# A change to a kernel

A Trainium2 kernel in raw Bass. Each change is traced through the code before it is run; then its result is given, and at the end why.

## The inputs

The reference program's inputs, by name, type and shape:

~~~text
x: float32 [32, 128, 128]
ctx_768: float32 [32, 128, 96]
mask_BxS_bk0: bool [32, 128]
L0_xattn_Wq: float32 [128, 128]
L0_xattn_Wkv: float32 [256, 96]
L0_ffn_router_w: float32 [128, 8]
L0_ffn_router_b: float32 [8]
L0_ffn_w1: float32 [8, 128, 256]
L0_ffn_b1: float32 [8, 256]
L0_ffn_w2: float32 [8, 256, 128]
L0_ffn_b2: float32 [8, 128]
L1_xattn_w_q: float32 [128, 1024]
L1_xattn_w_k: float32 [96, 1024]
L1_xattn_w_v: float32 [96, 1024]
L1_xattn_w_out: float32 [1024, 128]
L1_xattn_b_out: float32 [128]
L1_ffn_w_router: float32 [16, 128]
L1_ffn_gate_up_proj: float32 [16, 128, 512]
L1_ffn_down_proj: float32 [16, 256, 128]
L1_ffn_w_gate: float32 [256, 128]
L1_ffn_w_up: float32 [256, 128]
L1_ffn_w_down: float32 [128, 256]
~~~

## The kernel

This version passes the check below. Parts that the changes do not touch are left out, as marked.

~~~python
import numpy as np
import concourse.bass as bass
from concourse import mybir
from contextlib import ExitStack
F32 = mybir.dt.float32
BF16 = mybir.dt.bfloat16
I32 = mybir.dt.int32
U8 = mybir.dt.uint8
ALU = mybir.AluOpType
ACT = mybir.ActivationFunctionType
AX = mybir.AxisListType
NB = 32
P = 128
DM = 128
DC = 96
NH = 16
QH = 4
NQ = NH // QH
D0, D1 = 8, 64
NCH = NH * D1 // P
E0, F0, CAP = 8, 256, 1280
E1, F1 = 16, 256
EPS = 1e-5
LAST = NB - 1
def need(eng, sem, value):
    if isinstance(value, int) and value <= 0:
        return
    eng.wait_ge(sem, value)
def over_batches(eng, body):
    for b in range(-2, 3):
        body((b + 1) // 2, b - 2 * ((b + 1) // 2))
    with eng.Fori(1, NB // 2 - 2) as i:
        body(i, 1)
        body(i, 2)
    for b in range(NB - 3, NB + 2):
        body((b - 1) // 2, 2 - b % 2)
def inside(b):
    return not isinstance(b, int) or 0 <= b <= LAST
FILLS = (
    ((("q", 1), ("k", 1)), (("v", 1),), (), (("xT", 2),)),
    ((("q0", 1), ("k0", 1)), (("q1", 1), ("k1", 1)), (("v0", 1), ("oT0", -1)), (("v1", 1), ("oT1", -1), ("xT", 2))),
)
def number_fills(layer):
    numbers = {}
    for b in range(-2, NB + 2):
        for step in FILLS[layer]:
            for name, ahead in step:
                if 0 <= b + ahead <= LAST:
                    numbers[b, name] = len(numbers)
    return numbers
NUMBERS = (number_fills(0), number_fills(1))
def fill_of(layer, i, off, name):
    if isinstance(i, int):
        f = NUMBERS[layer][2 * i + off, name]
        return f % 2, f // 2
    per = sum(len(step) for step in FILLS[layer])
    f = NUMBERS[layer][2 + off, name]
    return f % 2, f // 2 + per * (i - 1)
def fill0(i, off, name):
    return fill_of(0, i, off, name)
def fill1(i, off, name):
    return fill_of(1, i, off, name)
NT0, PER = E0 * CAP // (2 * P), CAP // (2 * P)
NT1 = NB + E1
ZROW = E0 * CAP
RING = 8
ZR = 4
R0, R1 = 5, 4
LAG0, LAG1 = R0 + 3, R1 + 3
def over_pairs(eng, body):
    for i in range(2):
        body(i, 0)
        body(i, 1)
    with eng.Fori(2, NB // 2) as i:
        body(i, 0)
        body(i, 1)
    body(NB // 2, 0)
    body(NB // 2, 1)
def over_tiles0(eng, body, drain=2):
    for j in range(2 * PER):
        body(0, j)
    with eng.Fori(1, E0 // 2) as i:
        for j in range(2 * PER):
            body(i, j)
    for j in range(drain):
        body(E0 // 2, j)
def over_tiles1(eng, body, drain=2):
    for i in range(2):
        for u in range(R1):
            body(i, u)
    with eng.Fori(2, NT1 // R1) as i:
        for u in range(R1):
            body(i, u)
    for u in range(drain):
        body(NT1 // R1 + u // R1, u % R1)
def within(t, n):
    return not isinstance(t, int) or 0 <= t < n
def build(nc, a, out, stage=9):
    ctx = ExitStack()
    with ctx:
        def sb(name, shape, dt=F32):
            return ctx.enter_context(nc.sbuf_tensor(name, shape, dt))
        def sem(name):
            return ctx.enter_context(nc.semaphore(name))
# ... lines 105 to 118 left out
        wv0 = sb("wv0", [DC, DM])
        wq1 = sb("wq1", [DM, NH * D1])
        wk1 = sb("wk1", [DC, NH * D1])
        wv1 = sb("wv1", [DC, NH * D1])
        wo1 = sb("wo1", [P, NCH, DM])
        bo1 = sb("bo1", [P, DM])
        xn = [sb(f"xn{p}", [P, DM]) for p in range(2)]
        xnT = [sb(f"xnT{p}", [DM, P]) for p in range(2)]
        ctxT = [sb(f"ctxT{p}", [DC, P]) for p in range(2)]
        qpads = sb("qpads", [P, 2 * NH, P])
        qpad = [qpads[:, p * NH:(p + 1) * NH, :] for p in range(2)]
        kTs = sb("kTs", [P, 2 * NCH, P])
        kT = [kTs[:, p * NCH:(p + 1) * NCH, :] for p in range(2)]
        qT = [sb(f"qT{p}", [P, P]) for p in range(2)]
        qpadb = [sb(f"qpadb{p}", [P, NH, P], BF16) for p in range(2)]
        kTb = [sb(f"kTb{p}", [P, NCH, P], BF16) for p in range(2)]
        va0 = [[sb(f"va0{p}{n}", [P, NH, D0 + 1], BF16) for n in "hl"] for p in range(2)]
        va1 = [[sb(f"va1{p}{n}", [P, NH, D1 + 1], BF16) for n in "hl"] for p in range(2)]
        cm = [sb(f"cm{p}", [P, QH], BF16) for p in range(2)]
        cT = [sb(f"cT{p}", [QH, P], BF16) for p in range(2)]
        pT = [sb(f"pT{p}", [P, QH, P]) for p in range(2)]
        ph = [sb(f"ph{g}", [P, QH, P], BF16) for g in range(NQ)]
        pl = [sb(f"pl{g}", [P, QH, P], BF16) for g in range(NQ)]
        rden = sb("rden", [P, QH])
        o0 = sb("o0", [P, NH, D0])
        o1s = sb("o1s", [P, 2 * NH, D1])
        o1 = [o1s[:, p * NH:(p + 1) * NH, :] for p in range(2)]
        oT = sb("oT", [P, NCH, P])
        ysum = sb("ysum", [P, DM])
        xna = qpads
        tri = sb("tri", [P, P], BF16)
        ones = sb("ones", [P, P], BF16)
        rw = [sb("rw0", [DM, E0]), sb("rw1", [DM, E1])]
        rb0 = sb("rb0", [P, E0])
        rev = sb("rev", [P, E1])
        base0 = sb("base0", [P, E0])
        k128 = sb("k128", [P, NB])
        tiota = sb("tiota", [1, NT1])
        reset = sb("reset", [P, E1, NB])
        RT = [P, E1, NB]
        lg, pr, wk, oh1, oh2, rk = [sb(n, RT) for n in ("lg", "pr", "wk", "oh1", "oh2", "rk")]
        selb = sb("selb", RT, BF16)
        triw = wk[:, 0:P // NB, :].rearrange("p e b -> p (e b)")
        selw = rk[0:QH, :, :].rearrange("p e b -> p (e b)").rearrange("p (h n) -> p h n", h=QH)
        v1, v2, v3, v4 = [sb(n, [P, NB]) for n in ("v1", "v2", "v3", "v4")]
        wt = [sb(f"wt{k}", [P, NB]) for k in range(2)]
# ... lines 165 to 181 left out
        gu = sb("gu", [DM, E1, 2 * F1])
        dn = sb("dn", [P, E1, 2, DM])
        hid = [sb(f"hid{p}", [P, F1]) for p in range(2)]
        wgu = sb("wgu", [DM, 2 * F1])
        wdn = sb("wdn", [P, 2, DM])
        buf0 = nc.dram_tensor("buf0", (ZROW, DM), F32, kind="Internal").ap()
        eo0 = nc.dram_tensor("eo0", (ZROW + P, DM), F32, kind="Internal").ap()
        buf1 = nc.dram_tensor("buf1", (NT1 * P, DM), F32, kind="Internal").ap()
        eo1 = nc.dram_tensor("eo1", (NT1 * P, DM), F32, kind="Internal").ap()
        bank = [ctx.enter_context(nc.psum_tensor(f"bank{n}", [P, 512], F32)) for n in range(7)]
        cbank = ctx.enter_context(nc.psum_tensor("cbank", [P, 1024], BF16))
        s_bank, st_bank, pj_bank, o_bank = bank[0:2], bank[2:4], bank[4:6], bank[6]
        loaded = sem("loaded")
        masked = sem("masked")
        stat_done = sem("stat_done")
        ln_step = sem("ln_step")
        rstd_done = sem("rstd_done")
        const_done = sem("const_done")
        stored = sem("stored")
        zeroed = sem("zeroed")
        zset = sem("zset")
        rt = sem("rt")
        exp_in, exp_out = sem("exp_in"), sem("exp_out")
        sel_ready, rank_ready = sem("sel_ready"), sem("rank_ready")
        slots_ready = sem("slots_ready")
# ... lines 207 to 234 left out
        class Layer:
            def __init__(self, n):
# ... lines 237 to 243 left out
                self.qpad_done = sem(f"qpad_done{n}")
                self.cast_done = sem(f"cast_done{n}")
                self.kcast_done = sem(f"kcast_done{n}")
                self.vh_done = sem(f"vh_done{n}")
                self.ph_done = sem(f"ph_done{n}")
                self.pl_done = sem(f"pl_done{n}")
                self.c_full = sem(f"c_full{n}")
                self.c_free = sem(f"c_free{n}")
                self.st_full = sem(f"st_full{n}")
                self.exp_done = sem(f"exp_done{n}")
                self.pv_full = sem(f"pv_full{n}")
                self.rden_done = sem(f"rden_done{n}")
                self.pv_free = sem(f"pv_free{n}")
                self.y_full = sem(f"y_full{n}")
                self.y_free = sem(f"y_free{n}")
                self.x_done = sem(f"x_done{n}")
        L0, L1 = Layer(0), Layer(1)
        NZERO = -(-ZROW // (ZR * P)) + -(-NT1 // ZR) + 1
        with nc.Block() as block:
            NLOAD = 16 * 28
            @block.sync
            def _(sp):
                sp.dma_start(x[:, :, :], a["x"]).then_inc(loaded, 16)
                for dst, name in ((ident, "ident"), (selw, "sel"), (hmask, "hmask"), (mask8, "mask"),
                                  (mhalf, "mhalf"), (wq0, "wq0"), (wk0, "wk0"), (wv0, "wv0"),
# ... lines 269 to 272 left out
                    sp.dma_start(dst[(slice(None),) * len(dst.shape)], a[name]).then_inc(loaded, 16)
                def attention(L, fill, lastv):
                    def body(i, off):
                        b = 2 * i + off
                        if isinstance(b, int) and b < -1 or not inside(b + 1):
                            return
                        at = (b + 1) * P
                        if not isinstance(at, int):
                            at = sp.snap(at)
                        if inside(b - 1):
                            bk, k = fill(i, off - 2, lastv)
                            need(sp, L.pj_full[bk], k + 1)
                        sp.dma_start(ctxT[(off + 1) % 2][:, :], a["ctxT"][:, bass.ds(at, P)])\
                            .then_inc(L.ctx_in[(off + 1) % 2], 16)
                    over_batches(sp, body)
# ... lines 288 to 325 left out
                    def body(i, u):
                        t, us = R1 * i + u, (u - LAG1) % R1
                        if within(t, NT1):
                            need(sp, M1.xt_full, t - R1 + 1)
                            sp.dma_start(xs[u][:, 0, :], buf1[bass.ds(t * P, P), :]).then_inc(M1.xs_in[u], 16)
                        if within(t - LAG1, NT1):
                            sp.wait_ge(M1.y_evac, t - LAG1 + 1)
                            sp.dma_start(eo1[bass.ds((t - LAG1) * P, P), :], ysb[us][:, 0, :]).then_inc(M1.y_out[us], 16)
                    over_tiles1(sp, body, LAG1)
                if stage == 0:
                    sp.wait_ge(L0.x_done, NB)
                elif stage == 1:
                    sp.wait_ge(g_used, 2 * NB)
                elif stage == 2:
                    sp.wait_ge(L1.x_done, NB)
                else:
                    sp.wait_ge(g_used, 3 * NB)
# ... lines 343 to 345 left out
            def _(pool):
                for p in range(2):
                    for part in range(2):
                        nc.gpsimd.memset(va0[p][part][:, :, D0:D0 + 1], 1.0 - part).then_inc(const_done, 1)
                        nc.gpsimd.memset(va1[p][part][:, :, D1:D1 + 1], 1.0 - part).then_inc(const_done, 1)
                pool.wait_ge(loaded, NLOAD)
# ... lines 352 to 359 left out
                    def step(ins):
                        steps[0] += 1
                        ins.then_inc(ln_step, 1)
                        pool.wait_ge(ln_step, 9 * (n - 1) + steps[0])
# ... lines 364 to 377 left out
                def attention(L, fill, layer):
                    def body(i, off):
                        b = 2 * i + off
                        for g in range(NQ):
                            Q = NQ * b + g
                            if inside(b):
                                pool.wait_ge(L.exp_done, Q + 1)
                                pool.wait_ge(L.ph_done, Q + 1)
                                need(pool, L.pv_full, Q - 3)
                                nc.gpsimd.tensor_tensor(pl[g][:, :, :], pT[g % 2][:, :, :], ph[g][:, :, :],
                                                        ALU.subtract).then_inc(L.pl_done, 1)
                    over_batches(pool, body)
                attention(L0, fill0, 0)
                def keep_tokens(M):
                    def body(i, u):
                        b = 2 * i + u
                        if within(b, NB):
                            pool.wait_ge(M.xr_ready, b + 1)
                            nc.gpsimd.tensor_copy(xna[:, b, :], xn[u][:, :]).then_inc(M.xr_copied, 1)
                    over_pairs(pool, body)
                def scatter(M, ks, buf, bound):
                    for b in range(NB):
                        for k in ks:
                            nc.gpsimd.indirect_dma_start(
                                out=buf[:, :], out_offset=bass.IndirectOffsetOnAxis(ap=slot[k][:, b:b + 1], axis=0),
                                in_=xna[:, b, :], in_offset=None, bounds_check=bound, oob_is_err=False)\
                                .then_inc(M.scattered, 16)
                def gather(n0, ks, src):
                    n = n0
                    for b in range(NB):
                        for k in ks:
                            if n >= RING:
                                pool.wait_ge(g_used, n - RING + 1)
                            nc.gpsimd.indirect_dma_start(
                                out=gb[n % RING][:, :], out_offset=None, in_=src[:, :],
                                in_offset=bass.IndirectOffsetOnAxis(ap=slot[k][:, b:b + 1], axis=0))\
                                .then_inc(g_in[n % RING], 16)
                            n += 1
# ... lines 416 to 441 left out
            def _(pe):
                pe.wait_ge(loaded, NLOAD)
                pe.wait_ge(const_done, 12)
                def shifted(Q, g, j, last):
                    return nc.tensor.matmul(st_bank[g % 2][:, j * P:(j + 1) * P], sel[:, j, :], cT[g % 2][:, :],
                                            start=False, stop=last)
                def attention(L, fill, layer):
                    D = (D0, D1)[layer]
                    va = (va0, va1)[layer]
                    def evacuated(i, off, name):
                        bk, k = fill(i, off, name)
                        pe.wait_ge(L.pj_free[bk], k + 1)
                    def project(i, off, name, ahead):
                        b, p = 2 * i + off + ahead, (off + ahead) % 2
                        if not inside(b):
                            return
                        bk, k = fill(i, off, name)
                        need(pe, L.pj_free[bk], k)
                        ps = pj_bank[bk]
                        what, half = name[0], int(name[-1] == "1")
                        if name == "xT":
                            pe.wait_ge(L.xn_ready, b + 1)
                            last = nc.tensor.transpose(ps[:, 0:P], xn[p][:, :], ident[:, :])
                        elif what == "o":
                            pe.wait_ge(L.pv_free, NQ * b + 2 * half + 2)
                            for c in range(4):
                                last = nc.tensor.transpose(ps[:, c * P:(c + 1) * P],
                                                           o1[p][:, 8 * half + 2 * c:8 * half + 2 * c + 2, :], ident[:, :])
                        else:
                            if name in ("q", "q0"):
                                evacuated(i, off - 1, "xT")
                            if name in ("k", "k0"):
                                pe.wait_ge(L.ctx_in[p], 16 * (i + (off + 1) // 2 + 1))
                            if layer == 0 and what == "v":
                                last = nc.tensor.matmul(ps[:, 0:P], ctxT[p][:, :], wv0[:, :], start=True, stop=True)
                            elif what == "v":
                                last = nc.tensor.matmul(ps[:, :], ctxT[p][:, :], wv1[:, 512 * half:512 * (half + 1)],
                                                        start=True, stop=True)
                            else:
                                w = ((wq0, wk0), (wq1, wk1))[layer][what == "k"]
                                rhs = xnT[p] if what == "q" else ctxT[p]
                                for c in range(4 if layer else 1):
                                    n = 4 * half + c
                                    last = nc.tensor.matmul(ps[:, c * P:(c + 1) * P], w[:, n * P:(n + 1) * P],
                                                            rhs[:, :], start=True, stop=True)
                        last.then_inc(L.pj_full[bk], 1)
                    def body(i, off):
                        b = 2 * i + off
                        p, pn = off % 2, (off + 1) % 2
                        for g in range(NQ):
                            Q = NQ * b + g
# ... lines 493 to 495 left out
                            st = st_bank[g % 2]
                            if inside(b):
                                need(pe, L.exp_done, Q - 1)
                                if layer == 0:
                                    need(pe, L.ph_done, Q - 1)
                                    nc.tensor.matmul(st[:, :], kT[p][:, 0, :], qpad[p][:, QH * g:QH * (g + 1), :],
                                                     start=True, stop=False)
                                else:
# ... lines 504 to 519 left out
                            ps_ = p if g < 2 else pn
                            if inside(bs):
                                if layer == 0:
                                    pe.wait_ge(L.cast_done, NQ * bs + gs + 1)
                                    if gs == 0:
                                        pe.wait_ge(L.kcast_done, bs + 1)
                                elif gs % 2 == 0:
                                    pe.wait_ge(L.cast_done, 4 * bs + gs + 2)
                                need(pe, L.max_done, Q + 1)
                                for j in range(QH):
                                    h = QH * gs + j
                                    last = nc.tensor.matmul(s_bank[g % 2][:, j * P:(j + 1) * P], qpadb[ps_][:, h, :],
                                                            kTb[ps_][:, h // 2 if layer else 0, :], start=True, stop=True)
                                last.then_inc(L.s_full, 1)
                            for name, ahead in fills[1:]:
                                project(i, off, name, ahead)
                            if layer == 1 and g == 0 and inside(b - 2):
                                evacuated(i, off - 1, "oT1")
                                pe.wait_ge(L.pv_free, NQ * (b - 1) + (2 if inside(b - 1) else 0))
                                for c in range(NCH):
                                    last = nc.tensor.matmul(o_bank[:, 0:DM], oT[:, c, :], wo1[:, c, :],
                                                            start=(c == 0), stop=(c == NCH - 1))
                                last.then_inc(L.y_full, 1)
                            bo, go = b + (g - 2) // NQ, (g - 2) % NQ
                            po = p if g > 1 else pn
                            if inside(bo):
                                pe.wait_ge(L.pl_done, Q - 1)
                                if go == 0:
                                    evacuated(i, off - 1, "v" if layer == 0 else "v1")
                                need(pe, L.pv_free, Q - 2)
                                if layer == 1 and g == 0:
                                    need(pe, L.y_free, b - 1)
                                for j in range(QH):
                                    for n, (pp, part) in enumerate(((ph, 0), (ph, 1), (pl, 0), (pl, 1))):
                                        last = nc.tensor.matmul(o_bank[:, j * (D + 1):(j + 1) * (D + 1)],
                                                                pp[go][:, j, :], va[po][part][:, QH * go + j, :],
                                                                start=(n == 0), stop=(n == 3))
                                last.then_inc(L.pv_full, 1)
                    over_batches(pe, body)
                attention(L0, fill0, 0)
                def route(M, n):
                    E = (E0, E1)[n]
                    def transposed(b, u):
                        pe.wait_ge(M.xr_ready, b + 1)
                        need(pe, M.t_evac, b - 1)
                        nc.tensor.transpose(pj_bank[u][:, 0:P], xn[u][:, :], ident[:, :]).then_inc(M.t_full, 1)
                    def logits(b, u):
                        pe.wait_ge(M.t_evac, b + 1)
                        if n == 1:
                            need(pe, M.sh_done, b - 1)
                            for c in range(4):
                                nc.tensor.matmul(s_bank[u][:, c * P:(c + 1) * P], wgu[:, c * P:(c + 1) * P],
                                                 xnT[u][:, :], start=True, stop=True)
                        nc.tensor.matmul(o_bank[:, bass.ds(b * E, E)], xnT[u][:, :], rw[n][:, :],
                                         start=True, stop=True).then_inc(M.lg_done, 1)
                    def shared(b, u):
                        pe.wait_ge(M.sh_done, b + 1)
                        need(pe, M.sy_done, b - 1)
                        for c in range(2):
                            last = nc.tensor.matmul(st_bank[u][:, 0:DM], hT[u][:, c, 0:P], wdn[:, c, :],
                                                    start=(c == 0), stop=(c == 1))
                        last.then_inc(M.sy_full, 1)
                    def body(i, u):
                        b = 2 * i + u
                        if within(b, NB):
                            transposed(b, u)
                        if within(b - 1, NB):
                            logits(b - 1, 1 - u)
                        if n == 1 and within(b - 2, NB):
                            shared(b - 2, u)
                    over_pairs(pe, body)
                def ranks(n):
                    cols = (E0, E1)[n] * NB
                    flat = selb[:, 0:(E0, E1)[n], :].rearrange("p e b -> p (e b)")
                    pe.wait_ge(sel_ready, n + 1)
                    nc.tensor.matmul(s_bank[0][:, 0:cols], tri[:, :], flat, start=True, stop=True)
                    nc.tensor.matmul(s_bank[1][:, 0:cols], ones[:, :], flat, start=True, stop=True)\
                        .then_inc(rank_ready, 1)
# ... lines 598 to 634 left out
                if stage >= 3:
# ... lines 636 to 640 left out
                    def expert_of(u):
                        return pe.snap((now[u] if u >= 0 else before[u + R1]), min_val=0, max_val=E1 - 1)
                    def body(i, u):
# ... lines 644 to 650 left out
                        if within(t, NT1):
                            pe.wait_ge(M1.xs_in[u], 16 * (i + 1))
                            need(pe, M1.xt_evac, t - 1)
                            nc.tensor.transpose(pj_bank[q][:, 0:P], xs[u][:, 0, :], ident[:, :]).then_inc(M1.xt_full, 1)
                        if within(t - 1, NT1):
                            e = expert_of(u - 1)
# ... lines 657 to 660 left out
                        if within(t - 2, NT1):
                            pe.wait_ge(M1.h_done, t - 1)
                            need(pe, M1.ht_evac, t - 3)
                            for f in range(2):
                                last = nc.tensor.transpose(st_bank[q][:, f * P:(f + 1) * P], hid[q][:, f * P:(f + 1) * P],
                                                           ident[:, :])
                            last.then_inc(M1.ht_full, 1)
                        if within(t - 3, NT1):
# ... lines 669 to 671 left out
                            for f in range(2):
                                last = nc.tensor.matmul(o_bank[:, 0:DM], hT[1 - q][:, f, 0:P],
                                                        dn[:, bass.ds(e, 1), f, :].squeeze(1),
                                                        start=(f == 0), stop=(f == 1))
# ... lines 676 to 678 left out
            def _(act):
                def attention(L, fill, layer):
                    D = (D0, D1)[layer]
                    def take(i, off, name, ahead):
                        b, p = 2 * i + off + ahead, (off + ahead) % 2
                        if not inside(b):
                            return
                        bk, k = fill(i, off, name)
                        act.wait_ge(L.pj_full[bk], k + 1)
                        ps, what, half = pj_bank[bk], name[0], int(name[-1] == "1")
                        if name == "xT":
                            if inside(b - 2):
                                bq, kq = fill(i, off - 1, ("q", "q1")[layer])
                                need(act, L.pj_full[bq], kq + 1)
                            nc.scalar.copy(xnT[p][:, :], ps[:, 0:P]).then_inc(L.pj_free[bk], 1)
                        elif name == "q":
                            need(act, L.qpad_done, NQ * (b - 1))
                            nc.scalar.copy(qT[p][:, :], ps[:, 0:P]).then_inc(L.pj_free[bk], 1)
                        elif what == "q":
                            need(act, L.st_full, NQ * (b - 1))
                            for r in range(2):
                                rows = slice(D1 * r, D1 * (r + 1))
                                dst = qpad[p][rows, :, :].rearrange("p (c r) n -> p c r n", r=2)
                                last = nc.scalar.copy(dst[:, 4 * half:4 * half + 4, r, :],
                                                      ps[rows, :].rearrange("p (c n) -> p c n", c=4))
                            last.then_inc(L.pj_free[bk], 1)
                        elif what == "k":
                            need(act, L.st_full, NQ * (b - 1))
                            n = 4 if layer else 1
                            nc.scalar.copy(kT[p][:, 4 * half:4 * half + n, :], ps[:, 0:n * P])\
                                .then_inc(L.pj_free[bk], 1)
                        elif what == "v":
                            need(act, L.pv_full, NQ * (b - 1))
                            n = NH // 2 if layer else NH
                            nc.scalar.copy((va0, va1)[layer][p][0][:, n * half:n * half + n, 0:D],
                                           ps[:, 0:n * D].rearrange("p (h d) -> p h d", d=D)).then_inc(L.vh_done, 1)
                        else:
                            need(act, L.y_full, b)
                            nc.scalar.copy(oT[:, 4 * half:4 * half + 4, :], ps[:, :]).then_inc(L.pj_free[bk], 1)
                    def body(i, off):
                        b = 2 * i + off
                        pn = (off + 1) % 2
                        for g in range(NQ):
                            Q = NQ * b + g
# ... lines 723 to 725 left out
                            if inside(b + (g + 1) // NQ):
                                act.wait_ge(L.c_full, Q + 2)
                                need(act, L.st_full, Q)
                                nc.scalar.copy(cT[(g + 1) % 2][:, :], cbank[0:QH, 0:P]).then_inc(L.c_free, 1)
                            if inside(b):
                                act.wait_ge(L.st_full, Q + 1)
# ... lines 732 to 738 left out
                            if layer == 0:
                                bq, gq = (b, 3) if g == 0 else (b + 1, g - 1)
                                pq = off % 2 if g == 0 else pn
                                if inside(bq):
                                    act.wait_ge(L.qpad_done, NQ * bq + gq + 1)
                                    need(act, L.s_full, NQ * (bq - 2) + gq + 1)
                                    hs = slice(QH * gq, QH * gq + QH)
# ... lines 746 to 751 left out
                    def body(i, u):
                        b = 2 * i + u
                        if within(b, NB):
                            act.wait_ge(M.t_full, b + 1)
                            need(act, M.lg_done, b - 1)
                            nc.scalar.copy(xnT[u][:, :], pj_bank[u][:, 0:P]).then_inc(M.t_evac, 1)
                        if n == 1 and within(b - 1, NB):
                            act.wait_ge(M.lg_done, b)
                            need(act, M.sh_done, b - 2)
                            nc.scalar.activation(sg[1 - u][:, :, :], s_bank[1 - u][:, 0:2 * P], ACT.Silu)\
                                .then_inc(M.sg_done, 1)
# ... lines 763 to 806 left out
            def _(dve):
                dve.wait_ge(loaded, NLOAD)
                def stat(b):
                    nc.vector.bn_stats(stats[:, b, :], x[:, b, :]).then_inc(stat_done, 1)
                with dve.Fori(0, NB) as b:
                    stat(b)
                dve.wait_ge(rstd_done, 1)
                dve.wait_ge(masked, 1)
                nc.vector.tensor_tensor(rstd[:, :], rstd[:, :], mask[:, :], ALU.mult).then_inc(masked, 1)
                dve.wait_ge(masked, 2)
                def attention(L, fill, layer):
                    D = (D0, D1)[layer]
                    def normed(b, p):
                        nc.vector.tensor_scalar(xn[p][:, :], x[:, b, :], mean[:, bass.ds(b, 1)], rstd[:, bass.ds(b, 1)],
                                                ALU.subtract, ALU.mult).then_inc(L.xn_ready, 1)
                    def evacuated(i, off, name):
                        bk, k = fill(i, off, name)
                        dve.wait_ge(L.pj_free[bk], k + 1)
                    def low_values(i, off, name, ahead):
                        b, p = 2 * i + off + ahead, (off + ahead) % 2
                        if not inside(b):
                            return
                        bk, k = fill(i, off, name)
                        n = 2 if layer else 1
                        half, nh = int(name == "v1"), NH // n
                        va = (va0, va1)[layer][p]
                        dve.wait_ge(L.vh_done, n * b + half + 1)
                        need(dve, L.pv_full, NQ * (b - 1))
                        nc.vector.tensor_tensor(va[1][:, nh * half:nh * half + nh, 0:D],
                                                pj_bank[bk][:, 0:nh * D].rearrange("p (h d) -> p h d", d=D),
                                                va[0][:, nh * half:nh * half + nh, 0:D], ALU.subtract)\
                            .then_inc(L.pj_free[bk], 1)
                    def body(i, off):
                        b = 2 * i + off
                        p, pn = off % 2, (off + 1) % 2
                        for g in range(NQ):
                            Q = NQ * b + g
                            if layer == 0:
                                bq, gq = (b, 3) if g == 0 else (b + 1, g - 1)
                                pq = p if g == 0 else pn
                                if inside(bq):
                                    if gq == 0:
                                        evacuated(i, off, "q")
                                        evacuated(i, off, "k")
                                        need(dve, L.s_full, NQ * b)
                                        nc.vector.tensor_copy(kTb[pn][:, 0, :], kT[pn][:, 0, :])\
                                            .then_inc(L.kcast_done, 1)
                                    need(dve, L.st_full, NQ * (bq - 2) + gq + 1)
                                    hs = slice(QH * gq, QH * gq + QH)
                                    nc.vector.tensor_tensor(qpad[pq][:, hs, :],
                                                            qT[pq][:, :].unsqueeze(1).broadcast_to([P, QH, P]),
                                                            hmask[:, hs].unsqueeze(2).broadcast_to([P, QH, P]),
                                                            ALU.mult).then_inc(L.qpad_done, 1)
                            elif g < 2 and inside(b + 1):
                                need(dve, L.s_full, NQ * b)
                                hs, cs = slice(8 * g, 8 * g + 8), slice(4 * g, 4 * g + 4)
                                evacuated(i, off, f"q{g}")
                                nc.vector.tensor_copy(qpadb[pn][:, hs, :], qpad[pn][:, hs, :]).then_inc(L.cast_done, 1)
                                evacuated(i, off, f"k{g}")
                                nc.vector.tensor_copy(kTb[pn][:, cs, :], kT[pn][:, cs, :]).then_inc(L.cast_done, 1)
                            if g == 2 and inside(b + 2):
                                if inside(b):
                                    bx, kx = fill(i, off - 2, "xT")
                                    need(dve, L.pj_full[bx], kx + 1)
                                normed(b + 2, p)
                            for name, ahead in FILLS[layer][g]:
                                if name[0] == "v":
                                    low_values(i, off, name, ahead)
                            if layer == 1 and inside(b):
                                dve.wait_ge(L.exp_done, Q + 1)
                                need(dve, L.pv_full, Q - 3)
                                nc.vector.tensor_copy(ph[g][:, :, :], pT[g % 2][:, :, :]).then_inc(L.ph_done, 1)
                            if inside(b + (g + 2) // NQ):
                                dve.wait_ge(L.s_full, Q + 3)
                                need(dve, L.c_full, Q + 1)
                                nc.vector.reduce_max(cm[g % 2][:, :], s_bank[g % 2][:, :].rearrange("p (h k) -> p h k", h=QH),
                                                     AX.X).then_inc(L.max_done, 1)
                            if layer == 1 and g == 0 and inside(b - 2):
                                dve.wait_ge(L.y_full, b - 1)
                                nc.vector.tensor_tensor(ysum[:, :], o_bank[:, 0:DM], bo1[:, :], ALU.add)\
                                    .then_inc(L.y_free, 1)
                                dve.wait_ge(L.y_free, b - 1)
                                nc.vector.tensor_tensor(x[:, b - 2, :], x[:, b - 2, :], ysum[:, :], ALU.add)\
                                    .then_inc(L.x_done, 1)
                                dve.wait_ge(L.x_done, b - 1)
                                stat(b - 2)
                            bo, go = b + (g - 2) // NQ, (g - 2) % NQ
                            po = p if g > 1 else pn
                            if inside(bo):
                                dve.wait_ge(L.pv_full, Q - 1)
                                ov = o_bank[:, 0:QH * (D + 1)].rearrange("p (h d) -> p h d", d=D + 1)
                                nc.vector.reciprocal(rden[:, :], ov[:, :, D]).then_inc(L.rden_done, 1)
                                dve.wait_ge(L.rden_done, Q - 1)
                                o = o0 if layer == 0 else o1[po]
                                nc.vector.tensor_tensor(o[:, QH * go:QH * (go + 1), :], ov[:, :, 0:D],
                                                        rden[:, :].unsqueeze(2).broadcast_to([P, QH, D]), ALU.mult)\
                                    .then_inc(L.pv_free, 1)
                            if layer == 0 and inside(bo) and go == NQ - 1:
                                dve.wait_ge(L.pv_free, Q - 1)
                                nc.vector.tensor_tensor(x[:, bo, :], x[:, bo, :],
                                                        o0[:, :, :].rearrange("p h d -> p (h d)"), ALU.add)\
                                    .then_inc(L.x_done, 1)
                                dve.wait_ge(L.x_done, bo + 1)
                                stat(bo)
                    over_batches(dve, body)
                attention(L0, fill0, 0)
                chain = [0]
                def link(ins):
                    chain[0] += 1
                    ins.then_inc(rt, 1)
                    dve.wait_ge(rt, chain[0])
                def route(M, n, base):
                    dve.wait_ge(rstd_done, base)
                    def body(i, u):
                        b = 2 * i + u
                        if within(b, NB):
                            need(dve, M.t_full, b - 1)
                            need(dve, M.xr_copied, b - 1)
                            nc.vector.tensor_scalar(xn[u][:, :], x[:, b, :], mean[:, bass.ds(b, 1)],
                                                    rstd[:, bass.ds(b, 1)], ALU.subtract, ALU.mult)\
                                .then_inc(M.xr_ready, 1)
                            if n == 1:
                                nc.vector.tensor_scalar(xna[:, b, :], x[:, b, :], mean[:, bass.ds(b, 1)],
                                                        rstd[:, bass.ds(b, 1)], ALU.subtract, ALU.mult)\
                                    .then_inc(M.xr_copied, 1)
                        if n == 1 and within(b - 1, NB):
                            dve.wait_ge(M.sg_done, b)
                            need(dve, M.sy_full, b - 2)
                            nc.vector.tensor_tensor(hT[1 - u][:, :, 0:P], sg[1 - u][:, :, :],
                                                    s_bank[1 - u][:, 2 * P:4 * P].rearrange("p (c n) -> p c n", c=2),
                                                    ALU.mult).then_inc(M.sh_done, 1)
                        if n == 1 and within(b - 2, NB):
                            dve.wait_ge(M.sy_full, b - 1)
                            nc.vector.tensor_tensor(x[:, b - 2, :], x[:, b - 2, :], st_bank[u][:, 0:DM], ALU.add)\
                                .then_inc(M.sy_done, 1)
                    over_pairs(dve, body)
                def top(E, src, oh, best):
                    tt = nc.vector.tensor_tensor
                    by_token = "p e b -> p b e"
                    link(nc.vector.reduce_max(best[:, :], src[:, 0:E, :].rearrange(by_token), AX.X))
                    link(tt(wk[:, 0:E, :], src[:, 0:E, :], best[:, :].unsqueeze(1).broadcast_to([P, E, NB]), ALU.is_equal))
                    link(tt(wk[:, 0:E, :], wk[:, 0:E, :], rev[:, 0:E].unsqueeze(2).broadcast_to([P, E, NB]), ALU.mult))
                    link(nc.vector.reduce_max(v3[:, :], wk[:, 0:E, :].rearrange(by_token), AX.X))
                    link(tt(oh[:, 0:E, :], rev[:, 0:E].unsqueeze(2).broadcast_to([P, E, NB]),
                            v3[:, :].unsqueeze(1).broadcast_to([P, E, NB]), ALU.is_equal))
                def rank(n, E):
                    tt = nc.vector.tensor_tensor
                    dve.wait_ge(rank_ready, n + 1)
                    fl = "p e b -> p (e b)"
                    cols = E * NB
                    link(nc.vector.tensor_tensor_scan(wk[:, 0:E, :].rearrange(fl), reset[:, 0:E, :].rearrange(fl),
                                                      s_bank[1][:, 0:cols], 0.0, ALU.mult, ALU.add))
                    link(tt(rk[:, 0:E, :].rearrange(fl), wk[:, 0:E, :].rearrange(fl), s_bank[1][:, 0:cols], ALU.subtract))
                    link(tt(rk[:, 0:E, :].rearrange(fl), rk[:, 0:E, :].rearrange(fl), s_bank[0][:, 0:cols], ALU.add))
                def to_slot(E, oh, k, add):
                    link(nc.vector.tensor_tensor(wk[:, 0:E, :], oh[:, 0:E, :], rk[:, 0:E, :], ALU.mult))
                    link(nc.vector.reduce_sum(v4[:, :], wk[:, 0:E, :].rearrange("p e b -> p b e"), AX.X))
                    nc.vector.tensor_scalar(slot[k][:, :], v4[:, :], float(add), None, ALU.add).then_inc(slots_ready, 1)
                def add_gathered(n0, ks, weights, stats_too):
                    n = n0
                    for b in range(NB):
                        for k in ks:
                            dve.wait_ge(g_in[n % RING], 16 * (n // RING + 1))
                            g = gb[n % RING]
                            if weights:
                                nc.vector.scalar_tensor_tensor(x[:, b, :], g[:, :], wt[k][:, b:b + 1], x[:, b, :],
                                                               ALU.mult, ALU.add).then_inc(g_used, 1)
                            else:
                                nc.vector.tensor_tensor(x[:, b, :], x[:, b, :], g[:, :], ALU.add).then_inc(g_used, 1)
                            n += 1
                            dve.wait_ge(g_used, n)
# ... lines 978 to 980 left out
                if stage >= 1:
                    route(M0, 0, 2)
                    dve.wait_ge(M0.lg_done, NB)
                    E = E0
# ... lines 985 to 996 left out
                    top(E, pr, oh2, v2)
                    tt(selb[:, r, :], oh1[:, r, :], oh2[:, r, :], ALU.add).then_inc(sel_ready, 1)
                    link(tt(v3[:, :], v1[:, :], v2[:, :], ALU.add))
                    link(ts(v4[:, :], v3[:, :], 1e-9, None, ALU.max))
# ... lines 1001 to 1009 left out
                    def body(i, j):
                        q, t = j % 2, 2 * PER * i + j
                        if within(t - 2, NT0):
                            u = (j - 2) % (2 * PER) // PER
                            dve.wait_ge(M0.y_full, t - 1)
                            r = (j - 2) % R0
                            if within(t - 2 - R0, NT0):
                                dve.wait_ge(M0.y_out[r], 16 * (2 * PER // R0 * i + (j - 2) // R0))
                            nc.vector.tensor_tensor(ysb[r][:, :, :], st_bank[q][:, 0:2 * DM].rearrange("p (h d) -> p h d", h=2),
                                                    b2s[u][:, :].unsqueeze(1).broadcast_to([P, 2, DM]), ALU.add)\
                                .then_inc(M0.y_evac, 1)
# ... lines 1021 to 1025 left out
                if stage >= 3:
                    route(M1, 1, 4)
                    E = E1
# ... lines 1029 to 1053 left out
                    def body(i, u):
                        t, q = R1 * i + u, u % 2
                        if within(t - 1, NT1):
                            dve.wait_ge(M1.h_act, t)
                            need(dve, M1.ht_full, t - 3 + 1)
                            nc.vector.tensor_tensor(hid[1 - q][:, :], sg[1 - q][:, :, :].rearrange("p c n -> p (c n)"),
                                                    s_bank[1 - q][:, 2 * P:4 * P], ALU.mult).then_inc(M1.h_done, 1)
                        if within(t - 3, NT1):
                            dve.wait_ge(M1.y_full, t - 2)
                            r = (u - 3) % R1
                            if within(t - 3 - R1, NT1):
                                dve.wait_ge(M1.y_out[r], 16 * (i + (u - 3) // R1))
                            nc.vector.tensor_copy(ysb[r][:, 0, :], o_bank[:, 0:DM]).then_inc(M1.y_evac, 1)
                    over_tiles1(dve, body, 3)
                    add_gathered(2 * NB, (2,), False, False)
def kernel(x, ctx_768, mask_BxS_bk0, L0_xattn_Wq, L0_xattn_Wkv, L0_ffn_router_w, L0_ffn_router_b, L0_ffn_w1,
# ... lines 1070 to 1074 left out
    def lay(v):
        return np.ascontiguousarray(v)
# ... lines 1077 to 1119 left out
    a = {n: nc.dram_tensor(f"in_{n}", v.shape, mybir.dt.from_np(v.dtype), kind="ExternalInput").ap()
         for n, v in arrays.items()}
    out = nc.dram_tensor("out", (P, NB, DM), F32, kind="ExternalOutput").ap()
# ... lines 1123 to 1126 left out
~~~

## The check

Each version is built for the chip and then run in the instruction-level simulator with its race detector on. The run must end, and the outputs must be finite and agree with the reference within bounds. A version can fail by a data race, a semaphore race, a deadlock, NaN or inf, wrong values, a read of memory that it has not written, or a refusal by the build. The simulator fills memory that was never written with NaN and refuses most reads of bytes that still belong to an earlier tile.

## Change 1, to the kernel above

~~~diff
--- before.py
+++ after.py
@@ -37,7 +37,7 @@
 def inside(b):
     return not isinstance(b, int) or 0 <= b <= LAST
 FILLS = (
-    ((("q", 1), ("k", 1)), (("v", 1),), (), (("xT", 2),)),
+    ((("k", 1),), (("v", 1),), (("xT", 2),), (("q", 2),)),
     ((("q0", 1), ("k0", 1)), (("q1", 1), ("k1", 1)), (("v0", 1), ("oT0", -1)), (("v1", 1), ("oT1", -1), ("xT", 2))),
 )
 def number_fills(layer):
@@ -140,6 +140,8 @@
         ph = [sb(f"ph{g}", [P, QH, P], BF16) for g in range(NQ)]
         pl = [sb(f"pl{g}", [P, QH, P], BF16) for g in range(NQ)]
         rden = sb("rden", [P, QH])
+        oraw = sb("oraw", [P, NH, D0 + 1])
+        rden0 = sb("rden0", [P, NH])
         o0 = sb("o0", [P, NH, D0])
         o1s = sb("o1s", [P, 2 * NH, D1])
         o1 = [o1s[:, p * NH:(p + 1) * NH, :] for p in range(2)]
@@ -253,6 +255,7 @@
                 self.exp_done = sem(f"exp_done{n}")
                 self.pv_full = sem(f"pv_full{n}")
                 self.rden_done = sem(f"rden_done{n}")
+                self.o_done = sem(f"o_done{n}")
                 self.pv_free = sem(f"pv_free{n}")
                 self.y_full = sem(f"y_full{n}")
                 self.y_free = sem(f"y_free{n}")
@@ -469,7 +472,7 @@
                                                            o1[p][:, 8 * half + 2 * c:8 * half + 2 * c + 2, :], ident[:, :])
                         else:
                             if name in ("q", "q0"):
-                                evacuated(i, off - 1, "xT")
+                                evacuated(i, off - layer, "xT")
                             if name in ("k", "k0"):
                                 pe.wait_ge(L.ctx_in[p], 16 * (i + (off + 1) // 2 + 1))
                             if layer == 0 and what == "v":
@@ -688,7 +691,7 @@
                         ps, what, half = pj_bank[bk], name[0], int(name[-1] == "1")
                         if name == "xT":
                             if inside(b - 2):
-                                bq, kq = fill(i, off - 1, ("q", "q1")[layer])
+                                bq, kq = fill(i, off - 2, "q") if layer == 0 else fill(i, off - 1, "q1")
                                 need(act, L.pj_full[bq], kq + 1)
                             nc.scalar.copy(xnT[p][:, :], ps[:, 0:P]).then_inc(L.pj_free[bk], 1)
                         elif name == "q":
@@ -846,7 +849,7 @@
                                 pq = p if g == 0 else pn
                                 if inside(bq):
                                     if gq == 0:
-                                        evacuated(i, off, "q")
+                                        evacuated(i, off - 1, "q")
                                         evacuated(i, off, "k")
                                         need(dve, L.s_full, NQ * b)
                                         nc.vector.tensor_copy(kTb[pn][:, 0, :], kT[pn][:, 0, :])\
@@ -864,7 +867,19 @@
                                 nc.vector.tensor_copy(qpadb[pn][:, hs, :], qpad[pn][:, hs, :]).then_inc(L.cast_done, 1)
                                 evacuated(i, off, f"k{g}")
                                 nc.vector.tensor_copy(kTb[pn][:, cs, :], kT[pn][:, cs, :]).then_inc(L.cast_done, 1)
-                            if g == 2 and inside(b + 2):
+                            if layer == 0 and g == 2 and inside(b - 1):
+                                dve.wait_ge(L.pv_free, NQ * b)
+                                need(dve, L.o_done, b - 1)
+                                nc.vector.reciprocal(rden0[:, :], oraw[:, :, D]).then_inc(L.rden_done, 1)
+                            if layer == 0 and g == 3 and inside(b - 1):
+                                dve.wait_ge(L.o_done, b)
+                                nc.vector.tensor_tensor(x[:, b - 1, :], x[:, b - 1, :],
+                                                        o0[:, :, :].rearrange("p h d -> p (h d)"), ALU.add)\
+                                    .then_inc(L.x_done, 1)
+                            if layer == 0 and g == 0 and inside(b - 2):
+                                dve.wait_ge(L.x_done, b - 1)
+                                stat(b - 2)
+                            if g == 1 + layer and inside(b + 2):
                                 if inside(b):
                                     bx, kx = fill(i, off - 2, "xT")
                                     need(dve, L.pj_full[bx], kx + 1)
@@ -876,6 +891,12 @@
                                 dve.wait_ge(L.exp_done, Q + 1)
                                 need(dve, L.pv_full, Q - 3)
                                 nc.vector.tensor_copy(ph[g][:, :, :], pT[g % 2][:, :, :]).then_inc(L.ph_done, 1)
+                            if layer == 0 and g == 2 and inside(b - 1):
+                                dve.wait_ge(L.rden_done, b)
+                                need(dve, L.x_done, b - 1)
+                                nc.vector.tensor_tensor(o0[:, :, :], oraw[:, :, 0:D],
+                                                        rden0[:, :].unsqueeze(2).broadcast_to([P, NH, D]), ALU.mult)\
+                                    .then_inc(L.o_done, 1)
                             if inside(b + (g + 2) // NQ):
                                 dve.wait_ge(L.s_full, Q + 3)
                                 need(dve, L.c_full, Q + 1)
@@ -892,22 +913,20 @@
                                 stat(b - 2)
                             bo, go = b + (g - 2) // NQ, (g - 2) % NQ
                             po = p if g > 1 else pn
-                            if inside(bo):
+                            if layer == 0 and inside(bo):
+                                dve.wait_ge(L.pv_full, Q - 1)
+                                if go == 0:
+                                    need(dve, L.o_done, bo)
+                                nc.vector.tensor_copy(oraw[:, QH * go:QH * (go + 1), :], o_bank[:, 0:QH * (D + 1)])\
+                                    .then_inc(L.pv_free, 1)
+                            elif inside(bo):
                                 dve.wait_ge(L.pv_full, Q - 1)
                                 ov = o_bank[:, 0:QH * (D + 1)].rearrange("p (h d) -> p h d", d=D + 1)
                                 nc.vector.reciprocal(rden[:, :], ov[:, :, D]).then_inc(L.rden_done, 1)
                                 dve.wait_ge(L.rden_done, Q - 1)
-                                o = o0 if layer == 0 else o1[po]
-                                nc.vector.tensor_tensor(o[:, QH * go:QH * (go + 1), :], ov[:, :, 0:D],
+                                nc.vector.tensor_tensor(o1[po][:, QH * go:QH * (go + 1), :], ov[:, :, 0:D],
                                                         rden[:, :].unsqueeze(2).broadcast_to([P, QH, D]), ALU.mult)\
                                     .then_inc(L.pv_free, 1)
-                            if layer == 0 and inside(bo) and go == NQ - 1:
-                                dve.wait_ge(L.pv_free, Q - 1)
-                                nc.vector.tensor_tensor(x[:, bo, :], x[:, bo, :],
-                                                        o0[:, :, :].rearrange("p h d -> p (h d)"), ALU.add)\
-                                    .then_inc(L.x_done, 1)
-                                dve.wait_ge(L.x_done, bo + 1)
-                                stat(bo)
                     over_batches(dve, body)
                 attention(L0, fill0, 0)
                 chain = [0]
~~~

### Trace

1. The hunks in order.
 - `FILLS[0]` becomes k | v | xT(+2) | q(+2); this touches the `pj_bank` numbering.
 - New SBUF `oraw` [P,16,9] and `rden0` [P,16], 640 bytes per partition in all.
 - New semaphore `o_done` per layer.
 - PE: q waits on xT at `off - layer`.
 - ScalarE: the xT copy waits on q at `off - 2` in layer 0.
 - VectorE: `evacuated(i, off - 1, "q")`.
 - VectorE: a reciprocal at g=2, an x add at g=3 and a stat at g=0; `normed` at g = 1 + layer.
 - VectorE: a multiply into `o0` at g=2, after `low_values`.
 - VectorE: layer 0 evacuates `o_bank` with `tensor_copy` into `oraw`; the old per-quarter work and the old x add are removed.

2. Fill numbers in layer 0. At b=-2: xT(0)=0, q(0)=1. At b=-1: k=2, v=3, xT=4, q=5. In general k=4b+6, v=4b+7, xT=4b+8, q=4b+9. Bank 0 takes k and xT; bank 1 takes v and q. The last entries are xT and q of token 31 at b=29 (124, 125), then k and v at b=30 (126, 127). The global sequence is still xT, q, k, v per token, so bank assignment and alternation match the old ones. For a register i, `f // 2 + per * (i - 1)` uses per=4, and two batches hold 8 fills, 4 per bank, so the formula holds.

3. Do all lookups exist? `evacuated(i, off - 1, "q")` runs for b=-1..30, giving keys -2..29; all are present. `fill(i, off - 2, "q")` runs when token-2 = b is inside, b=0..29, giving keys -2..27. `fill(i, off - 2, "xT")` under `inside(b)` and `inside(b + 2)` uses the same keys. No key is missing.

4. Does q read the right `xnT`? At b=0, PE step 2 transposes token 2 from `xn[0]`, and ScalarE copies it to `xnT[0]`. At step 3 `p = (off + ahead) % 2` is 0, and `evacuated(i, off - layer, "xT")` with layer 0 names the xT fill of the same b, number 8: bank 0, `pj_free[0] >= 5`. That is token 2's copy. Layer 1 still gets `off - 1`. For overwriting, ScalarE waits `pj_full` for `fill(i, off - 2, "q")`, which at b=0 is number 1, q of token 0, the previous reader of `xnT[0]`. Ordered both ways.

5. Does `qT` survive? The q copy of token b+2 needs `qpad_done >= 4*(b+1)`, so tokens 0..b are finished; token b's last quarter is made at VectorE g=0 of b. VectorE at g=1 of b waits q of batch b-1, token b+1, number 4b+5: bank 1, `pj_free[1] >= 2b+3`. The next bank-1 fill, v at b, is number 4b+7 and is not issued before that free, because of `need(pe, L.pj_free[bk], k)`. So VectorE's and ScalarE's increments of `pj_free[1]` are serialized, and no wait can be met by the wrong one.

6. `normed` at g=1. It overwrites `xn[p]` after the `pj_full` of token b's transpose. PE step 2 waits `xn_ready >= b+3`, which it delivers. Could this cycle? VectorE reaches that line after step 0's waits and the step-1 waits on q and k evacuation. k is projected at PE step 0 and q at the previous step 3, so VectorE needs nothing from PE step 2. At b=-2, `normed(0)` runs at g=1, then xT and q follow; no early wait is left unfed.

7. Is there a cycle through ScalarE? PE's q at step 3 waits for ScalarE's xT copy of step 2, one step back, the same distance as the old xT at step 3 to q at step 0. k now comes two steps after xT; v at step 1 comes two steps after q; q at step 3 comes two after VectorE's `low_values` at step 1. Each chain is as loose as before or looser. The lines holding the ScalarE call of `take` and PE's first fill are left out, so their place inside a step is not read; the printed `fills[1:]` does not exclude an empty or one-entry step.

8. Context loads. SP waits `pj_full` for v at `off - 2`; PE still issues k at step 0 and v at step 1. The TensorE page of the Trainium skill says matmuls start and complete in program order, so v's completion also covers k's read of `ctxT`.

9. The new normalization, middle trip b=5. Token 4's quarters are evacuated at b=4 g=2, g=3 and b=5 g=0, g=1, so `pv_free` reaches 20. At g=2 `wait_ge(L.pv_free, 20)` covers all writes of `oraw`. `need(L.o_done, 4)` covers token 3's multiply, the last reader of `rden0`. The reciprocal brings `rden_done` to 5, which the multiply awaits. `need(L.x_done, 4)` covers token 3's x add, the last reader of `o0`. The multiply brings `o_done` to 5. Later in the same step quarter 0 of token 5 waits `o_done >= 5` before overwriting `oraw`; the reciprocal's read also precedes it through `rden_done`. At g=3 the add awaits `o_done >= 5` and raises `x_done` to 5. At b=6 g=0 `x_done >= 5` precedes `stat(4)`. These explicit waits answer the VectorE page's warning that the drain does not make a same-engine read-after-write safe.

10. First and last trips. At b=1: `pv_free >= 4`, the `o_done` and `x_done` needs are 0 and are skipped, and every quarter of `oraw` has been written. At b=32 quarters 2 and 3 of token 31 land at g=0 and g=1, `pv_free` is 128, and the reciprocal, multiply and add follow. `over_batches` reaches b=33, where g=0 runs `stat(31)` after `x_done >= 32`. Totals stay at 32 adds and 32 stats. Removed with the old block were its waits on `pv_free` and `x_done`; their replacements are in step 9.

11. `o_bank` reuse. The copy waits `pv_full >= Q-1` and increments `pv_free` once per quarter, so PE's `need(pe, L.pv_free, Q - 2)` keeps its meaning. After the layer, route's first `o_bank` write follows `xr_ready`, which comes after VectorE's wait for `pv_free >= 128`. No bank collision arises.

12. Is the copy legal? The output is `oraw[:, 4go:4go+4, :]`, [P,4,9], contiguous, 36 fp32; the input is `o_bank[:, 0:36]`. Ranks differ, counts agree. Passing code gives ScalarE copies such mixed ranks (`oT[:, 4 * half:4 * half + 4, :]` from `ps[:, :]`); that is not proof for VectorE's copy, and the Trainium skill does not say. Layout is right: head j begins at 9j on both sides. VectorE may read fp32 from PSUM. The multiply's operands are both [P,16,8] with a broadcast `rden0`, in SBUF, starting at partition 0.

13. Space and semaphores: 640 bytes and two semaphores; allocations are partly left out, so no total can be formed, and the growth is small.

14. Weighing. No printed line opens a race, a cycle or a wrong count. The riskiest new access is quarter 0 overwriting `oraw` while the previous token is still being normalized; `need(dve, L.o_done, bo)` closes it. What remains is the mixed-rank `tensor_copy` at the builder and the unseen lines. The forecast is a pass.

Verdict before the run: it passes the check (chance of passing: 87 in 100).

### Result

The version passed the check.

## Why change 1 passed

A near version failed with a data race:

~~~text
PsumBankConflict: PSUM bank conflict (core 0): PE WRITE(bank6) and the earlier DVE READ(bank6) both use PSUM bank 6, partitions 0-31, and nothing orders them: the earlier instruction is DVE instruction #54 and engine PE is only synchronized with DVE instructions through #51.
Prior Instruction I-7104 : DVE TensorTensor wait:S[rden_done0]>=1 out=[dt.float32@o0_set:[[128, 128], [1, 32]]] in=[dt.float32@bank6_set:[[512, 128], [9, 4], [1, 8]], dt.float32@rden_set:[[4, 128], [1, 4], [0, 8]]] op=AluOpType.mult  update:S[pv_free0]++1
[cut]
~~~

From that version to this one (the hunks that bear on the fault; 4 others are left out):

~~~diff
--- before.py
+++ after.py
@@ -192,6 +194,4 @@
         cbank = ctx.enter_context(nc.psum_tensor("cbank", [P, 1024], BF16))
         s_bank, st_bank, pj_bank, o_bank = bank[0:2], bank[2:4], bank[4:6], bank[6]
-        def o_half(g):
-            return 2 * P * (g % 2)
         loaded = sem("loaded")
         masked = sem("masked")
@@ -549,11 +550,10 @@
                                 if go == 0:
                                     evacuated(i, off - 1, "v" if layer == 0 else "v1")
-                                need(pe, L.pv_free, Q - 3 + layer)
-                                at = 0 if layer else o_half(g)
+                                need(pe, L.pv_free, Q - 2)
                                 if layer == 1 and g == 0:
                                     need(pe, L.y_free, b - 1)
                                 for j in range(QH):
                                     for n, (pp, part) in enumerate(((ph, 0), (ph, 1), (pl, 0), (pl, 1))):
-                                        last = nc.tensor.matmul(o_bank[:, at + j * (D + 1):at + (j + 1) * (D + 1)],
+                                        last = nc.tensor.matmul(o_bank[:, j * (D + 1):(j + 1) * (D + 1)],
                                                                 pp[go][:, j, :], va[po][part][:, QH * go + j, :],
                                                                 start=(n == 0), stop=(n == 3))
@@ -823,6 +823,4 @@
                         nc.vector.tensor_scalar(xn[p][:, :], x[:, b, :], mean[:, bass.ds(b, 1)], rstd[:, bass.ds(b, 1)],
                                                 ALU.subtract, ALU.mult).then_inc(L.xn_ready, 1)
-                    def heads(at, D):
-                        return o_bank[:, at:at + QH * (D + 1)].rearrange("p (h d) -> p h d", d=D + 1)
                     def evacuated(i, off, name):
                         bk, k = fill(i, off, name)
@@ -870,15 +868,16 @@
                                 evacuated(i, off, f"k{g}")
                                 nc.vector.tensor_copy(kTb[pn][:, cs, :], kT[pn][:, cs, :]).then_inc(L.cast_done, 1)
-                            bd, gd = b + (g - 3) // NQ, (g - 3) % NQ
-                            if layer == 0 and inside(bd):
-                                dve.wait_ge(L.rden_done, Q - 2)
-                                if gd == 0:
-                                    need(dve, L.x_done, bd)
-                                nc.vector.tensor_tensor(o0[:, QH * gd:QH * (gd + 1), :], heads(o_half(gd), D)[:, :, 0:D],
-                                                        rden[:, :].unsqueeze(2).broadcast_to([P, QH, D]), ALU.mult)\
-                                    .then_inc(L.pv_free, 1)
+                            if layer == 0 and g == 2 and inside(b - 1):
+                                dve.wait_ge(L.pv_free, NQ * b)
+                                need(dve, L.o_done, b - 1)
+                                nc.vector.reciprocal(rden0[:, :], oraw[:, :, D]).then_inc(L.rden_done, 1)
                             if layer == 0 and g == 3 and inside(b - 1):
-                                dve.wait_ge(L.x_done, b)
-                                stat(b - 1)
+                                dve.wait_ge(L.o_done, b)
+                                nc.vector.tensor_tensor(x[:, b - 1, :], x[:, b - 1, :],
+                                                        o0[:, :, :].rearrange("p h d -> p (h d)"), ALU.add)\
+                                    .then_inc(L.x_done, 1)
+                            if layer == 0 and g == 0 and inside(b - 2):
+                                dve.wait_ge(L.x_done, b - 1)
+                                stat(b - 2)
                             if g == 1 + layer and inside(b + 2):
                                 if inside(b):
@@ -911,13 +916,11 @@
                             if layer == 0 and inside(bo):
                                 dve.wait_ge(L.pv_full, Q - 1)
-                                nc.vector.reciprocal(rden[:, :], heads(o_half(g), D)[:, :, D]).then_inc(L.rden_done, 1)
-                            if layer == 0 and g == 2 and inside(b - 1):
-                                dve.wait_ge(L.pv_free, NQ * b)
-                                nc.vector.tensor_tensor(x[:, b - 1, :], x[:, b - 1, :],
-                                                        o0[:, :, :].rearrange("p h d -> p (h d)"), ALU.add)\
-                                    .then_inc(L.x_done, 1)
-                            if layer == 1 and inside(bo):
+                                if go == 0:
+                                    need(dve, L.o_done, bo)
+                                nc.vector.tensor_copy(oraw[:, QH * go:QH * (go + 1), :], o_bank[:, 0:QH * (D + 1)])\
+                                    .then_inc(L.pv_free, 1)
+                            elif inside(bo):
                                 dve.wait_ge(L.pv_full, Q - 1)
-                                ov = heads(0, D)
+                                ov = o_bank[:, 0:QH * (D + 1)].rearrange("p (h d) -> p h d", d=D + 1)
                                 nc.vector.reciprocal(rden[:, :], ov[:, :, D]).then_inc(L.rden_done, 1)
                                 dve.wait_ge(L.rden_done, Q - 1)
~~~

The easiest place to break was `o_bank`, which is bank 6. Layer 0 now leaves normalization until a quarter or more later, so a late `o_bank` read could overlap the next matmuls. `need(pe, L.pv_free, Q - 2)` makes quarter Q-2 wait for every earlier evacuation. The one layer-0 read of the bank, the `tensor_copy` into `oraw`, carries the `pv_free` increment. The reciprocal and multiply then read only SBUF, ordered by `pv_free`, `rden_done` and `o_done`.

The near version used `need(pe, L.pv_free, Q - 3 + layer)`, one quarter looser in layer 0, and put alternate quarters in halves 256 columns apart. At b=0, g=3 VectorE multiplies quarter 0 from bank 6 after `rden_done0>=1` and raises `pv_free0`. That is the message's I-7104. The PE write is not named; it is likely quarter 1, issued at Q=3, where `need` gets 0 and waits for nothing. The halves are disjoint columns of one bank.

The deciding rule is in the message and the PSUM page alike: two engines may not use the same bank and 32-partition quadrant unordered. That disjoint columns are no excuse is the page's statement; the message names only the bank and the partitions. The page measured on trn2 that such a pair raises `PSUM_COLLISION`; the near version on a chip is not run.

The trace in hindsight. The forecast was right. Step 11 decided it, by `need(pe, L.pv_free, Q - 2)`; steps 9 and 10 closed the new buffers.

Step 7 is false at "Each chain is as loose as before or looser". On bank 1, v at step 1 to the next q was three steps (to step 0 of the next batch) and is now two (to step 3). On bank 0, k to the next xT was three steps and is now two. No cycle follows. Step 7 also rested on left-out lines for the place of the ScalarE `take` call and PE's first fill; the pass settles that doubt, and step 12's on the copy's mixed ranks, and step 13's on space.

To carry over. When a change defers normalization of a PSUM result, check that the producer's wait covers the last PSUM read of the previous group in that bank. Disjoint columns of one bank do not separate two engines; evacuating to SBUF and freeing on that copy does.
